# A change to a kernel

A Trainium2 kernel in Tile for eight cores. Each change is traced through the code before it is run; then its result is given, and at the end why.

## The inputs

The reference program's inputs, by name, type and shape, before any split over the cores:

~~~text
x: bfloat16 [2, 2048, 512]
ctx_1024: bfloat16 [2, 77, 512]
cond_1024: bfloat16 [2, 512]
L0_xcond_Wq: bfloat16 [512, 512]
L0_xcond_bq: bfloat16 [512]
L0_xcond_Wkv: bfloat16 [512, 1024]
L0_xcond_bkv: bfloat16 [1024]
L0_xcond_Wp: bfloat16 [512, 512]
L0_xcond_bp: bfloat16 [512]
L0_xcond_Wss_q: bfloat16 [512, 1024]
L0_xcond_bss_q: bfloat16 [1024]
L0_xcond_Wss_kv: bfloat16 [512, 1024]
L0_xcond_bss_kv: bfloat16 [1024]
L1_xcond_ada_w: bfloat16 [512, 3072]
L1_xcond_ada_b: bfloat16 [3072]
L1_xcond_qkv_w: bfloat16 [512, 1536]
L1_xcond_qkv_b: bfloat16 [1536]
L1_xcond_self_o_w: bfloat16 [512, 512]
L1_xcond_self_o_b: bfloat16 [512]
L1_xcond_norm2_g: bfloat16 [512]
L1_xcond_norm2_b: bfloat16 [512]
L1_xcond_q_w: bfloat16 [512, 512]
L1_xcond_q_b: bfloat16 [512]
L1_xcond_kv_w: bfloat16 [512, 1024]
L1_xcond_kv_b: bfloat16 [1024]
L1_xcond_cross_o_w: bfloat16 [512, 512]
L1_xcond_cross_o_b: bfloat16 [512]
L1_xcond_mlp_w1: bfloat16 [512, 2048]
L1_xcond_mlp_b1: bfloat16 [2048]
L1_xcond_mlp_w2: bfloat16 [2048, 512]
L1_xcond_mlp_b2: bfloat16 [512]
~~~

## The kernel

This version passes the check below. Parts that the changes do not touch are left out, as marked.

~~~python
from contextlib import ExitStack
import concourse.bass as bass
import concourse.tile as tile
from concourse import mybir
from concourse.masks import make_identity
BF = mybir.dt.bfloat16
F32 = mybir.dt.float32
AF = mybir.ActivationFunctionType
ALU = mybir.AluOpType
AX = mybir.AxisListType
GROUPS = [list(range(8))]
INV = 32 ** -0.5
ALL = ("core_a", "core_b", "hbm")
VEC_ROWS = [
    ("L0_xcond_bss_q", 8),
    ("L0_xcond_bss_kv", 8),
    ("L1_xcond_ada_b", 24),
    ("L0_xcond_bq", 4),
    ("L0_xcond_bkv", 8),
    ("L1_xcond_qkv_b", 12),
    ("L1_xcond_norm2_g", 4),
    ("L1_xcond_norm2_b", 4),
# ... lines 23 to 26 left out
def input_shard_spec():
    return {
        "x": (None, ALL, None),
        "L0_xcond_Wss_q": (None, ALL),
        "L0_xcond_Wss_kv": (None, ALL),
        "L1_xcond_ada_w": (None, ALL),
    }
def kernel(tc, ins, outs):
    with ExitStack() as ctx:
        build(tc, ins, outs, ctx)
def build(tc, ins, outs, ctx):
    nc = tc.nc
    out = outs[0]
    I = {k.replace("L0_xcond_", "a_").replace("L1_xcond_", "b_"): v for k, v in ins.items()}
    def pool(name, bufs=1, **kw):
        return ctx.enter_context(tc.tile_pool(name=name, bufs=bufs, **kw))
# ... lines 43 to 46 left out
    opool = pool("opool", bufs=2)
    arena = pool("arena")
    KB = 1024
    SPLIT = 35 * KB
    lo, hi = [0], [SPLIT]
    def at(cursor, shape, dtype, name, bufs=1):
        n = 1
        for d in shape[1:]:
            n *= d
        n *= 2 if dtype == BF else 4
        n = (n + 31) // 32 * 32
        off = cursor[0]
        cursor[0] += n * bufs
        assert cursor is not lo or cursor[0] <= SPLIT, (name, cursor[0])
        def make():
            return arena.tile(shape, dtype, offset=off, tag=name, name=name, bufs=bufs)
        return make
    def order(later, first, sync=False):
        cls = mybir.DependencyClass.Sync if sync else mybir.DependencyClass.NoSync
        tc.add_manual_dep(
            getattr(later, "ins", later),
            getattr(first, "ins", first).name,
            mybir.DependencyInfo(cls, mybir.DependencyReason.DATA),
            reason="issue order",
        )
        return later
    ident = const.tile([128, 128], BF, name="ident")
    make_identity(nc, ident[:])
    kb_t, v33_t = {}, {}
    for name in "ab":
# ... lines 77 to 79 left out
        else:
            kb_t[name] = const.tile([128, 4, 2, 308], BF, name="Kblk_b")
            v33_t[name] = const.tile([128, 2, 16, 33], BF, name="v33_b")
# ... lines 83 to 85 left out
    headmask = const.tile([128, 4], F32, name="headmask")
# ... lines 87 to 89 left out
    def load_w(name, cursor=None, after=None):
        w = I[name]
        shape = [128, w.shape[0] // 128, w.shape[1]]
        t = at(cursor, shape, BF, f"w_{name}")() if cursor else const.tile(shape, BF, name=f"w_{name}")
        ld = nc.sync.dma_start(out=t[:], in_=w[:, :].rearrange("(k p) n -> p k n", p=128))
        if after is not None:
            order(ld, after, sync=True)
        return t
    cst = const.tile([8, 128], BF, name="cst")
    nc.scalar.dma_start(out=cst[:], in_=ins["cond_1024"][:, :].rearrange("b (k p) -> (b k) p", p=128))
    x_sb = at(lo, [128, 4, 512], BF, "x_sb")()
    ctx_sb = const.tile([128, 2, 512], BF, name="ctx_sb")
# ... lines 102 to 123 left out
    neghalf = const.tile([128, 4], F32, name="neghalf")
    nc.gpsimd.memset(neghalf[:], -0.5)
    psum_a = tc.tile_pool(name="psA", bufs=8, space=bass.MemoryType.PSUM)
    psA = psum_a.__enter__()
    pe_us = [0.0]
    def mm(o_, lhsT, rhs, **kw):
        n = 1
        for d in rhs.shape[1:]:
            n *= d
        pe_us[0] += max(n, 52) / 1950
        return nc.tensor.matmul(o_, lhsT=lhsT, rhs=rhs, **kw)
    def transpose(o_, i_):
        n = i_.shape[0]
        pe_us[0] += 128 / 1950
        nc.tensor.transpose(o_, i_, ident[:n, :n])
    pe_order = tc.manual_schedule(engines={mybir.EngineType.PE})
    pe_order.__enter__()
    def keep_warm(pp, n, tag="g"):
        ps = pp.tile([128, 512], F32, tag=tag, name="warm")
        for _ in range(n):
            mm(
                ps[:], lhsT=ident[:], rhs=kb_t["b"][:].rearrange("p c b t -> p (c b t)")[:, 0:512], start=True, stop=True
            )
    cps = psA.tile([128, 8], BF, tag="g", name="cps0")
    transpose(cps[:], cst[:, :])
    th = const.tile([128, 8], F32, name="th")
    sT = const.tile([128, 2, 4], BF, name="sT")
# ... lines 151 to 154 left out
    mps = psA.tile([128, 5, 2], F32, tag="g", name="mps")
    for j in range(5):
        w, c0 = ((wss_q, 0), (wss_kv, 0), (adaw, 0), (adaw, 1), (adaw, 2))[j]
        for k in range(4):
            mm(
                mps[:, j, :], lhsT=w[:, k, 128 * c0 : 128 * c0 + 128], rhs=sT[:, :, k], start=k == 0, stop=k == 3
            )
    mymod = const.tile([128, 10], F32, name="mymod")
    nc.scalar.activation(mymod[:], mps[:].rearrange("p j b -> p (j b)"), AF.Copy, scale=0.5)
    evmod = const.tile([128, 8, 10], F32, name="evmod")
# ... lines 165 to 171 left out
    wp = load_w("a_Wp", hi, after=sent)
    order(x_load[1](), sent, sync=True)
    every_q = [const.tile([128, 8, 256], BF, name=f"every_q{b}") for b in range(2)]
    every_k = [const.tile([128, 8, 128], BF, name=f"every_k{b}") for b in range(2)]
    wqk_in = const.tile([128, 4, 1024], BF, name="wqk_in")[:]
    wqk = at(hi, [128, 4, 1024], BF, "wqk")()
    wv = at(hi, [128, 4, 512], BF, "wv")()
    qkvw_in = I["b_qkv_w"][:, :].rearrange("(k p) n -> p k n", p=128)
    order(nc.sync.dma_start(out=wqk_in, in_=qkvw_in[:, :, 0:1024]), sent, sync=True)
    order(nc.sync.dma_start(out=wv[:], in_=qkvw_in[:, :, 1024:1536]), sent, sync=True)
    ow = load_w("b_self_o_w", after=sent)
    kvw = load_w("b_kv_w", after=sent)
    cow = load_w("b_cross_o_w", after=sent)
    q2w = load_w("b_q_w", after=sent)
    def bcast(name, cursor=None):
        t = at(cursor, [128, 512], BF, f"bc_{name}")() if cursor else const.tile([128, 512], BF, name=f"bc_{name}")
        ld = nc.gpsimd.dma_start(out=t[:], in_=I[name][:].partition_broadcast(128))
        order(ld, sent)
        return t
# ... lines 191 to 193 left out
    b2_bc = bcast("b_mlp_b2")
    keep_warm(psA, 5)
    vps = psA.tile([128, 128], BF, tag="g", name="vps")
    transpose(vps[:, :nrows], st[:nrows, :])
    vecs = const.tile([128, nrows], F32, name="vecs")
    nc.vector.tensor_copy(vecs[:], vps[:, :nrows])
    vecb = const.tile([128, nrows], BF, name="vecb")
    nc.gpsimd.tensor_copy(vecb[:], vecs[:])
    def col(name, i=0, n=1):
        return vecs[:, offs[name] + i : offs[name] + i + n]
    qkb = const.tile([128, 8], F32, name="qkb")
    for qk in range(2):
        for s2 in range(2):
            i0 = offs["b_qkv_b"] + 4 * qk
            nc.gpsimd.tensor_copy(
                qkb[64 * qk : 64 * qk + 64, :].rearrange("p (c s) -> p s c", s=2)[:, s2, :],
                vecs[64 * s2 : 64 * s2 + 64, i0 : i0 + 4],
            )
    mb = const.tile([128, 8, 5], F32, name="mb")
# ... lines 213 to 218 left out
    M = const.tile([128, 8, 5, 2], F32, name="M")
    nc.vector.tensor_tensor(
        M[:],
        evmod[:].rearrange("p r (j b) -> p r j b", b=2),
        mb[:].unsqueeze(3).to_broadcast([128, 8, 5, 2]),
        ALU.add,
    )
    Mb = const.tile([128, 8, 5, 2], BF, name="Mb")
# ... lines 227 to 232 left out
    def stats(xin, mv, n):
        s6 = small.tile([128, 6], F32, tag="s6", name="s6")
        order(nc.vector.bn_stats(s6[:n, :], xin), stats_after[0])
        nc.vector.bn_aggr(mv, s6[:n, :])
    def rstd(mv, n, m, eps):
        ve = small.tile([128, 4], F32, tag="ve", name="ve")
        nc.vector.tensor_scalar_add(ve[:n, :m], mv[:n, :m, 1], eps)
        rs = small.tile([128, 4], F32, tag="rs", name="rs")
        last_rs[0] = nc.gpsimd.tensor_tensor(rs[:n, :m], ve[:n, :m], neghalf[:n, :m], ALU.pow)
        return rs
    def layernorm(xin, n, eps, tag):
        mv = small.tile([128, 4, 2], F32, tag="mv", name="mv")
        stats(xin, mv[:n, 0, :], n)
        rs = rstd(mv, n, 1, eps)
        xn = work.tile([128, 512], BF, tag="xn_" + tag, name="xn")
        nc.vector.tensor_scalar(
            out=xn[:n, :], in0=xin, scalar1=mv[:n, 0, 0:1], scalar2=rs[:n, 0:1], op0=ALU.subtract, op1=ALU.mult
        )
        return xn
    xn_mk = at(hi, [128, 512], BF, "xn", bufs=4)
    def ln_pair(xs, eps, act):
        mv = small.tile([128, 4, 2], F32, tag="mv4", name="mv4")
# ... lines 255 to 257 left out
        nm = small.tile([128, 4], F32, tag="nm", name="nm")
        nc.vector.scalar_tensor_tensor(
            out=nm[:, 0:2], in0=mv[:, 0:2, 0], scalar=-1.0, in1=rs[:, 0:2], op0=ALU.mult, op1=ALU.mult
        )
        res = []
        for w in range(2):
            xn = xn_mk()
            if w and act:
                nc.scalar.activation(xn[:], xs(w), AF.Identity, bias=nm[:, w : w + 1], scale=rs[:, w : w + 1])
            else:
                nc.vector.tensor_scalar(
                    out=xn[:], in0=xs(w), scalar1=rs[:, w : w + 1], scalar2=nm[:, w : w + 1], op0=ALU.mult, op1=ALU.add
                )
            res.append(xn)
        return res
    def pair_T(xn, pp, act, warm=0):
        if act:
            pss = [pp.tile([128, 2, 2, 128], BF, tag="g", name="pairT") for _ in range(2)]
        else:
            whole = pp.tile([128, 4, 2, 128], BF, tag="g", name="pairT")
            pss = [whole[:, 0:2, :, :], whole[:, 2:4, :, :]]
        for w in range(2):
            for c in range(4):
                transpose(pss[c // 2][:, c % 2, w, :], xn[w][:, c * 128 : (c + 1) * 128])
            if w == 0 and warm:
                keep_warm(pp, warm)
        return pss
    def pair_modulate(dst, pss, scale, shift, act):
        for c in range(4):
            src = pss[c // 2][:, c % 2, :, :].rearrange("p w t -> p (w t)")
            if c >= 2 and act:
                nc.scalar.activation(dst(c), src, AF.Identity, bias=shift(c), scale=scale(c))
            else:
                nc.vector.tensor_scalar(
                    out=dst(c), in0=src, scalar1=scale(c), scalar2=shift(c), op0=ALU.mult, op1=ALU.add
                )
    def to_channels(xn, ps_pool, act=False, scale=None, shift=None):
        hT = work.tile([128, 4, 128], BF, tag="hT", name="hT")
        n = 2 if act else 4
        for c0 in range(0, 4, n):
            ps = ps_pool.tile([128, n, 128], BF, tag="g", name="tps")
            for c in range(n):
                transpose(ps[:, c, :], xn[:, (c0 + c) * 128 : (c0 + c + 1) * 128])
            if scale is None:
                (nc.scalar.copy if c0 else nc.vector.tensor_copy)(hT[:, c0 : c0 + n, :], ps[:])
                continue
            for c in range(n):
                k = c0 + c
                if c0:
                    nc.scalar.activation(hT[:, k, :], ps[:, c, :], AF.Identity, bias=shift(k), scale=scale(k))
                else:
                    nc.vector.tensor_scalar(
                        out=hT[:, k, :], in0=ps[:, c, :], scalar1=scale(k), scalar2=shift(k), op0=ALU.mult, op1=ALU.add
                    )
        return hT
    def ctx_T(src_tok, cT, pp, mod=None):
        for b in range(2):
            ps = pp.tile([128, 4, 128], BF, tag="g", name="cps")
            for c in range(4):
                transpose(ps[:, c, :77], src_tok[b][:77, c * 128 : (c + 1) * 128])
            if mod is None:
                nc.vector.tensor_copy(cT[:, :, b, :], ps[:, :, :77])
            else:
                for c in range(4):
                    if b:
                        nc.scalar.activation(
                            cT[:, c, b, :], ps[:, c, :77], AF.Identity, bias=mod(4 + c, b), scale=mod(c, b)
                        )
                    else:
                        nc.vector.tensor_scalar(
                            out=cT[:, c, b, :],
                            in0=ps[:, c, :77],
                            scalar1=mod(c, b),
                            scalar2=mod(4 + c, b),
                            op0=ALU.mult,
                            op1=ALU.add,
                        )
        return cT
    def ctx_k(cT, w, kbias, name, pp, late=None):
        kb = kb_t[name]
        def fill(c, b, ps):
            nc.vector.scalar_tensor_tensor(
                out=kb[:, c, b, :].rearrange("p (h t) -> p h t", h=4),
                in0=ps[:, b, :].unsqueeze(1).to_broadcast([128, 4, 77]),
                scalar=vecs[:, offs[kbias] + c : offs[kbias] + c + 1],
                in1=headmask[:].unsqueeze(2).to_broadcast([128, 4, 77]),
                op0=ALU.add,
                op1=ALU.mult,
            )
        for c in range(4):
            ps = pp.tile([128, 2, 77], F32, tag="g", name="kps")
            for k in range(4):
                mm(
                    ps[:], lhsT=w[:, k, c * 128 : (c + 1) * 128], rhs=cT[:, k, :, :], start=k == 0, stop=k == 3
                )
            fill(c, 0, ps)
            if late is None:
                fill(c, 1, ps)
            else:
                late.append(lambda c=c, ps=ps: fill(c, 1, ps))
            yield
    def ctx_v(cT, w, name, pp, act):
        v33 = v33_t[name]
        for b in range(2):
            ps = pp.tile([128, 512], F32, tag="g", name="vps2")
            for k in range(4):
                mm(
                    ps[:77, :], lhsT=cT[:, k, b, :], rhs=w[:, k, 512:1024], start=k == 0, stop=k == 3
                )
            cp = nc.scalar.copy if act else nc.vector.tensor_copy
            cp(v33[:77, b, :, 0:32], ps[:77, :].rearrange("p (h d) -> p h d", d=32))
            yield
    def softmax(qT, kb, b, pp, act=False):
        ss = work.tile([128, 16, 77], BF, tag="ss", name="ss")
        P = work.tile([128, 16, 77], BF, tag="P", name="P")
        for c in range(4):
            sp = pp.tile([128, 4, 77], F32, tag="g", name="sps")
            mm(
                sp[:].rearrange("p a b -> p (a b)"), lhsT=qT(c), rhs=kb[:, c, b, :], start=True, stop=True
            )
            mx = small.tile([128, 4], F32, tag="mx", name="mx")
            nc.vector.tensor_reduce(mx[:], sp[:], AX.X, ALU.max)
            if act and c % 2:
                nmx = small.tile([128, 4], F32, tag="nmx", name="nmx")
# ... lines 382 to 384 left out
                        P[:, 4 * c + h, :], sp[:, h, :], AF.Exp, scale=INV, bias=nmx[:, h : h + 1]
                    )
            else:
                nc.vector.tensor_tensor(
                    ss[:, 4 * c : 4 * c + 4, :], sp[:], mx[:].unsqueeze(2).to_broadcast([128, 4, 77]), ALU.subtract
                )
                if act:
                    nc.scalar.activation(P[:, 4 * c : 4 * c + 4, :], ss[:, 4 * c : 4 * c + 4, :], AF.Exp, scale=INV)
                elif c % 2:
                    nc.scalar.activation(
                        P[:, 4 * c - 4 : 4 * c + 4, :], ss[:, 4 * c - 4 : 4 * c + 4, :], AF.Exp, scale=INV
                    )
            if c % 2:
                yield
        return P
    def p_transposed(P, pp, act):
        PT = work.tile([128, 16, 128], BF, tag="PT", name="PT")
        for half in range(2):
            tp = pp.tile([128, 8, 128], BF, tag="g", name="ptps")
            for h in range(8):
                transpose(tp[:77, h, :], P[:, 8 * half + h, :])
            cp = nc.scalar.copy if act is True or (act == "half" and half) else nc.vector.tensor_copy
            cp(PT[:77, 8 * half : 8 * half + 8, :], tp[:77, :, :])
            yield
        return PT
    def apply_v(PT, v33, b, pp):
        O = work.tile([128, 16, 32], BF, tag="O", name="O")
        for half in range(2):
            op = pp.tile([128, 8, 33], F32, tag="g", name="ops")
            for h in range(8):
                mm(
                    op[:, h, :],
                    lhsT=PT[:77, 8 * half + h, :],
                    rhs=v33[:77, b, 8 * half + h, :],
                    start=True,
                    stop=True,
                )
            rl = small.tile([128, 8], F32, tag="rl", name="rl")
            nc.vector.reciprocal(rl[:], op[:, :, 32])
            nc.vector.tensor_tensor(
                O[:, 8 * half : 8 * half + 8, :], op[:, :, 0:32], rl[:].unsqueeze(2).to_broadcast([128, 8, 32]), ALU.mult
            )
            yield
        return O
    def proj(lT, w, pp):
        ps = pp.tile([128, 512], F32, tag="g", name="pps")
        for k in range(4):
            mm(ps[:], lhsT=lT(k), rhs=w[:, k, :], start=k == 0, stop=k == 3)
        return ps
    def run(gen):
        while True:
            try:
                next(gen)
            except StopIteration as e:
                return e.value
    def v_bias_row(t, name, w, bc, pp):
        off = offs[name] + {"b_qkv_b": 8}.get(name, 4)
        ps = pp.tile([128, 512], F32, tag="g", name="vbps")
        for k in range(4):
            mm(
                ps[:], lhsT=vecb[:, off + k : off + k + 1].to_broadcast([128, 128]), rhs=w[:, k, :], start=k == 0, stop=k == 3
            )
        nc.vector.tensor_tensor(t[:], ps[:], bc[:], ALU.add)
        return t
    x1 = const.tile([128, 4, 512], F32, name="x1")
    every_v = const.tile([128, 2, 8, 132], BF, name="every_v")
# ... lines 451 to 456 left out
    row0_mk = at(lo, [128, 512], F32, "row_a")
    keep_warm(psA, 8)
    xns = [ln_pair(lambda w: x_sb[:, w, :], 1e-5, True)]
    cn = [layernorm(ctx_sb[:77, b, :], 77, 1e-5, "x") for b in range(2)]
    hTb, qTb, mine_v = {}, {}, {}
    def modulate0(b, pp, act):
        hTb[b] = hTb_mk[b]()
        pair_modulate(
            lambda c: hTb[b][:, c, :], pair_T(xns[b], pp, act), lambda c: mod_q(c, b), lambda c: mod_q(4 + c, b), act
        )
    def qproj0(b, pp, act):
        qT = qTb[b] = qTb_mk[b]()
        for cp in range(2):
            ps = pp.tile([128, 2, 256], F32, tag="g", name="qps")
            for c2 in range(2):
                c = 2 * cp + c2
                for k in range(4):
                    mm(
                        ps[:, c2, :], lhsT=wq[:, k, c * 128 : (c + 1) * 128], rhs=hTb[b][:, k, :], start=k == 0, stop=k == 3
                    )
            c = 2 * cp
            if act and cp:
                for c2 in range(2):
                    nc.scalar.activation(qT[:, c + c2, :], ps[:, c2, :], AF.Identity, bias=col("a_bq", c + c2))
            else:
                nc.vector.tensor_tensor(
                    qT[:, c : c + 2, :], ps[:], col("a_bq", c, 2).unsqueeze(2).to_broadcast([128, 2, 256]), ALU.add
                )
            yield
    def alltoall(whole, *pairs):
        with tc.collective(replica_groups=GROUPS, shared_outs=whole, sems=1) as cc:
            (recv,) = cc.sems
            inc = 0
            for dst, src in pairs:
                inc += cc.remote_dma_broadcast_einops(dst, src, remote_sem=recv, rearrange="R p S c -> S p R c")
            cc.wait_inc(recv, inc, acquire=whole)
            return cc.last_trigger
    late_k, xn1 = [], []
    def ln_tile(xin, eps, act):
        mv = small.tile([128, 4, 2], F32, tag="mv", name="mv")
# ... lines 497 to 499 left out
        if act:
            nm = small.tile([128, 4], F32, tag="nm", name="nm")
            nc.vector.scalar_tensor_tensor(
                out=nm[:, 0:1], in0=mv[:, 0, 0:1], scalar=-1.0, in1=rs[:, 0:1], op0=ALU.mult, op1=ALU.mult
            )
            nc.scalar.activation(xn[:], xin, AF.Identity, bias=nm[:, 0:1], scale=rs[:, 0:1])
        else:
            nc.vector.tensor_scalar(
                out=xn[:], in0=xin, scalar1=mv[:, 0, 0:1], scalar2=rs[:, 0:1], op0=ALU.subtract, op1=ALU.mult
            )
        return xn
    def block0(b, pp, act):
# ... lines 512 to 516 left out
        for w in range(2):
            if b == 0 and w == 0:
                yield from ctx_v(cT0, wkv, "a", pp, act)
            Ps.append((yield from softmax(qcol(w), kb_t["a"], b, pp, act)))
            if b == 0 and w == 1:
                row0 = v_bias_row(row0_mk(), "a_bkv", wp, bp_bc, pp)
                for t in range(4):
                    nc.gpsimd.tensor_tensor(x1[:, t, :], x_sb[:, t, :], row0[:], ALU.add)
        for f in late_k:
            f()
        late_k.clear()
        for w in range(2):
            if act and w == 0:
                keep_warm(pp, 3)
            PTs.append((yield from p_transposed(Ps[w], pp, "half" if act else False)))
            Os.append((yield from apply_v(PTs[w], v33_t["a"], b, pp)))
        yield
        pss = pair_T([O_[:].rearrange("p h d -> p (h d)") for O_ in Os], pp, act)
        OT = arena_OT[b]()
        for h in range(2):
            (nc.scalar.copy if act and h else nc.vector.tensor_copy)(
                OT[:, 2 * h : 2 * h + 2, :].rearrange("p c t -> p (c t)"), pss[h][:].rearrange("p c w t -> p (c w t)")
            )
        if act:
            keep_warm(pp, 2)
        yield
        yield
        for w in range(2):
# ... lines 545 to 547 left out
            if act:
                xn1.append(ln_tile(x1[:, t, :], 1e-6, w))
            yield
        xn = xn1 if act else ln_pair(lambda w: x1[:, 2 * b + w, :], 1e-6, act)
        if act:
            keep_warm(pp, 7)
        yield 4
        hT = hTall_mk[b]()
# ... lines 556 to 560 left out
        if act:
            keep_warm(pp, 2)
        mine = mine_qk_mk[b]()
        for rp in range(4):
            ps = pp.tile([128, 2, 256], F32, tag="g", name="qkps")
            for i in range(2):
                for k in range(4):
                    mm(
                        ps[:, i, :],
                        lhsT=wqk[:, k, 256 * rp + 128 * i : 256 * rp + 128 * i + 128],
# ... lines 571 to 574 left out
            r = 2 * rp
            if act and rp % 2:
                for i in range(2):
                    nc.scalar.activation(mine[:, r + i, :], ps[:, i, :], AF.Identity, bias=qkb[:, r + i : r + i + 1])
            else:
                stats_after[0] = nc.vector.tensor_tensor(
                    mine[:, r : r + 2, :], ps[:], qkb[:, r : r + 2].unsqueeze(2).to_broadcast([128, 2, 256]), ALU.add
                )
            yield
# ... lines 584 to 590 left out
        for w in range(2):
            ps = proj(lambda k: hT[:, k, 128 * w : 128 * w + 128], wv[:], pp)
            cp = nc.scalar.copy if act and w else nc.vector.tensor_copy
            cp(mine_v[b][:, :, w, :, 0:32], ps[:].rearrange("p (s h d) -> p s h d", s=8, h=2))
            yield
# ... lines 596 to 599 left out
    for b in range(2):
        mine_v[b] = mine_v_mk[b]()
        nc.gpsimd.memset(mine_v[b][:, :, :, :, 32:33], 1.0)
    for k in range(4):
        nc.gpsimd.tensor_copy(
            wqk[:, k, :].rearrange("p (r q c) -> p q r c", q=2, c=64),
            wqk_in[:, k, :].rearrange("p (q r c) -> p q r c", q=2, c=64),
        )
    modulate0(0, psA, True)
    keep_warm(psA, 2)
    cT0 = ctx_T(cn, cT0_mk(), psA, mod=mod_kv)
    run(block0(0, psA, True))
    pe_order.__exit__(None, None, None)
    psum_a.__exit__(None, None, None)
    def psum(name, bufs):
        return ctx.enter_context(
            tc.tile_pool(name=name, bufs=bufs, space=bass.MemoryType.PSUM, reuse_waits="tile")
        )
    SIZES = (3, 2)
    ps_sc = psum("ps_sc", 1)
    ps_acc = psum("ps_acc", 1)
    ps_g = psum("ps_g", 2)
    pw = [SPLIT]
    PW = {}
    for name, shape, dt, bufs in (
        ("t1", [128, 512], F32, 2),
        ("x2", [128, 512], F32, 2),
        ("x3", [128, 512], F32, 2),
        ("xb", [128, 512], F32, 2),
        ("gh", [128, 4, 128], BF, 2),
        ("gs", [128, 4, 128], BF, 2),
        ("y", [128, 512], BF, 2),
        ("every", [128, 8, 256], BF, 2),
        ("gT", [128, 16, 128], BF, 2),
    ):
        PW[name] = at(pw, shape, dt, "pw_" + name, bufs)
    assert pw[0] <= hi[0], (pw[0], hi[0])
    wm = [0]
    w1_mk = at(wm, [128, 4, 2048], BF, "w1")
    w2_mk = at(wm, [128, 16, 512], BF, "w2")
    assert wm[0] <= SPLIT
    W = {}
    def load_mlp():
        W[1], W[2] = w1_mk(), w2_mk()
        for k in range(4):
            nc.sync.dma_start(out=W[1][:, k, :], in_=I["b_mlp_w1"][128 * k : 128 * k + 128, :])
            yield
            yield
        for k in range(4):
            nc.sync.dma_start(
                out=W[2][:, 4 * k : 4 * k + 4, :],
                in_=I["b_mlp_w2"][512 * k : 512 * k + 512, :].rearrange("(k p) n -> p k n", p=128),
            )
            yield
            yield
    g_msa, g_half, gb2 = [], [], []
    row2 = const.tile([128, 512], F32, name="row2")
    def gate_rows(ps, c0, b):
        for c in range(4):
            mm(
                ps[:, 128 * c : 128 * c + 128],
                lhsT=Mb[:, (c0 + c) // 3, 2 + (c0 + c) % 3, b : b + 1].to_broadcast([128, 128]),
                rhs=ident[:],
                start=True,
                stop=True,
            )
    def prep():
        row1 = v_bias_row(const.tile([128, 512], F32, name="row1"), "b_qkv_b", ow, so_bc, ps_g)
        yield
        yield
        for b in range(2):
            ps = ps_g.tile([128, 512], F32, tag="g", name="gps")
            gate_rows(ps, 8, b)
            g = const.tile([128, 512], F32, name=f"gmsa{b}")
            nc.vector.tensor_copy(g[:], ps[:])
            g_msa.append(g)
            gr = const.tile([128, 512], BF, name=f"gr{b}")
            nc.vector.tensor_tensor(gr[:], ps[:], row1[:], ALU.mult)
            grs.append(gr)
            yield
            yield
        cT1 = ctx_T([ctx_sb[:, 0, :], ctx_sb[:, 1, :]], const.tile([128, 4, 2, 77], BF, name="cT_b"), ps_g)
        yield
        for _ in ctx_k(cT1, kvw, "b_kv_b", "b", ps_g):
            yield
            yield
        for _ in ctx_v(cT1, kvw, "b", ps_g, False):
            yield
            yield
        v_bias_row(row2, "b_kv_b", cow, co_bc, ps_g)
        yield
        for b in range(2):
            ps = ps_g.tile([128, 512], F32, tag="g", name="gps")
            gate_rows(ps, 20, b)
            g = const.tile([128, 512], F32, name=f"ghalf{b}")
            nc.vector.tensor_scalar_mul(g[:], ps[:], 0.5)
            g_half.append(g)
            t2 = const.tile([128, 512], F32, name=f"gb2{b}")
            nc.vector.tensor_tensor(t2[:], ps[:], b2_bc[:], ALU.mult)
            gb2.append(t2)
            yield
            yield
    grs, b1_done, gelu_on, in_mlp = [], [], [], []
    def block0_b1():
        yield
        xns.append(ln_pair(lambda w: x_sb[:, 2 + w, :], 1e-5, False))
        modulate0(1, ps_g, False)
        yield
        yield from block0(1, ps_g, False)
        b1_done.append(True)
    def gelu_tanh(gT, ps, mg):
        h = PW["gh"]()
        nc.vector.tensor_tensor(
            h[:], ps[:], col("b_mlp_b1", 4 * mg, 4).unsqueeze(2).to_broadcast([128, 4, 128]), ALU.add
        )
        z = PW["gs"]()
        nc.vector.tensor_mul(z[:], h[:], h[:])
        nc.vector.scalar_tensor_tensor(
            out=z[:], in0=z[:], scalar=1.0 / 0.044715, in1=h[:], op0=ALU.add, op1=ALU.mult
        )
        nc.scalar.activation(z[:], z[:], AF.Tanh, scale=0.7978845608028654 * 0.044715)
        nc.vector.scalar_tensor_tensor(
            out=gT[:, 4 * mg : 4 * mg + 4, :], in0=z[:], scalar=1.0, in1=h[:], op0=ALU.add, op1=ALU.mult
        )
    def gather_out(y, t, c0, n):
        b = t // 2
        if t == 3:
            h = 2 if c0 else 0
            every = kvw[:, h : h + 2, :].rearrange("p a (b c) -> p (a b) c", c=256)
        else:
            every = PW["every"]()[:]
        with tc.collective(replica_groups=GROUPS, shared_outs=[every], sems=1) as cc:
            (recv,) = cc.sems
            inc = cc.remote_dma_broadcast_einops(
                every, y[:, c0 : c0 + n], remote_sem=recv, repeat="R p f -> S p R f"
            )
            cc.wait_inc(recv, inc, acquire=[every])
        nc.sync.dma_start(
            out=out[b].rearrange("(r w t) c -> w t r c", r=8, w=2)[t % 2][:, :, c0 : c0 + n], in_=every
        )
    def wait(n):
        yield n
    class TailBanks:
        def __init__(self):
            self.n = 0
        def tile(self, shape, dtype, tag, name):
            self.n += 1
            return ps_sc.tile(shape, dtype, tag=f"sc{self.n % 2}", name=name)
    def post(t, orecv, tail):
        b = t // 2
        pp = TailBanks() if tail else ps_g
        yield from wait(5)
        OT = to_channels(orecv[:].rearrange("p r c -> p (r c)"), pp, bool(last_post))
        yield from wait(2)
        ps = proj(lambda k: OT[:, k, :], ow, pp)
        t1 = PW["t1"]()
        nc.vector.tensor_tensor(t1[:], ps[:], g_msa[b][:], ALU.mult)
        x2 = PW["x2"]()
        nc.vector.tensor_tensor(x2[:], t1[:], x1[:, t, :], ALU.add)
        xn = layernorm(x2[:], 128, 1e-6, "x")
        xp2 = PW["xb"]()
        order(nc.gpsimd.tensor_tensor(xp2[:], x2[:], row2[:], ALU.add), last_rs[0])
        yield from wait(5)
        hT = to_channels(xn, pp, bool(last_post), lambda c: col("b_norm2_g", c), lambda c: col("b_norm2_b", c))
        yield from wait(2)
        qT = work.tile([128, 4, 128], BF, tag="qT", name="qT")
        n = 2 if last_post else 4
        for c0 in range(0, 4, n):
            ps = pp.tile([128, n, 128], F32, tag="g", name="qps")
            for c in range(n):
                for k in range(4):
                    mm(
                        ps[:, c, :],
                        lhsT=q2w[:, k, (c0 + c) * 128 : (c0 + c + 1) * 128],
# ... lines 774 to 780 left out
            else:
                nc.vector.tensor_tensor(
                    qT[:, 0:n, :], ps[:], col("b_q_b", 0, n).unsqueeze(2).to_broadcast([128, n, 128]), ALU.add
                )
        yield from wait(2)
        P = yield from softmax(lambda c: qT[:, c, :], kb_t["b"], b, pp, bool(last_post))
        if tail:
            pre = small.tile([128, 1], F32, tag="ve", name="pre")
            nc.scalar.activation(pre[:], P[:, 15, 76:77], AF.Gelu_apprx_tanh)
            gelu_on.append(True)
        yield from wait(2)
        PT = yield from p_transposed(P, pp, "half" if last_post else False)
        O = yield from apply_v(PT, v33_t["b"], b, pp)
        yield
        OT = to_channels(O[:].rearrange("p h d -> p (h d)"), pp, bool(last_post))
        yield from wait(2)
        ps = proj(lambda k: OT[:, k, :], cow, pp)
        x3 = PW["x3"]()
        nc.vector.tensor_tensor(x3[:], ps[:], xp2[:], ALU.add)
        xn = layernorm(x3[:], 128, 1e-6, "x")
        xp3 = PW["xb"]()
        order(nc.gpsimd.tensor_tensor(xp3[:], x3[:], gb2[b][:], ALU.add), last_rs[0])
        yield from wait(5)
        hT = to_channels(xn, pp, bool(last_post), lambda c: ada(16 + c, b), lambda c: ada(12 + c, b))
        yield from wait(2)
        if tail:
            in_mlp.append(True)
        while last_post and not gelu_on:
            yield
        gT = PW["gT"]()
        native = bool(gelu_on)
        again = 0 if tail else 1
        for mg in range(4):
            ps = pp.tile([128, 4, 128], F32, tag="g", name="m1ps")
            for m in range(4):
                mm_ = 4 * mg + m
                for k in range(4):
                    mm(
                        ps[:, m, :],
                        lhsT=W[1][:, k, 128 * mm_ : 128 * mm_ + 128],
                        rhs=hT[:, k, :],
                        start=k == 0,
# ... lines 823 to 836 left out
        for c0 in (0, 256):
            n = 256
            ps = pp.tile([128, n], F32, tag="g", name="m2ps")
            for m in range(16):
                if m % 4 == 3:
                    yield again
                mm(ps[:], lhsT=gT[:, m, :], rhs=W[2][:, m, c0 : c0 + n], start=m == 0, stop=m == 15)
            nc.vector.scalar_tensor_tensor(
                out=t3[:, c0 : c0 + n],
                in0=ps[:],
                scalar=2.0 if native else 1.0,
                in1=g_half[b][:, c0 : c0 + n],
                op0=ALU.mult,
                op1=ALU.mult,
            )
            nc.vector.tensor_tensor(y[:, c0 : c0 + n], t3[:, c0 : c0 + n], xp3[:, c0 : c0 + n], ALU.add)
            gather_out(y, t, c0, n)
    RATE = 0.22
    tasks, sleep, last_post = [], {}, []
    clock, credit = [0], [0.0]
    def add_task(g):
        tasks.append(g)
        sleep[id(g)] = 0
    add_task(load_mlp())
    add_task(block0_b1())
    add_task(prep())
    def advance(g):
        before = pe_us[0]
        r = next(g, StopIteration)
        if r is StopIteration:
            tasks.remove(g)
            return None
        sleep[id(g)] = clock[0] + (1 if r is None else r)
        return pe_us[0] - before
    def step(rate=RATE):
        clock[0] += 1
        credit[0] = min(credit[0] + rate, 1.0)
        for g in list(tasks):
            if credit[0] > 0 and sleep[id(g)] <= clock[0]:
                credit[0] -= advance(g) or 0.0
    def send_o(t, osbs, safe=False):
        if t == 0 and not safe:
            for b in range(2):
                for w in range(2):
                    nc.gpsimd.tensor_tensor(x1[:, 2 * b + w, :], x1[:, 2 * b + w, :], grs[b][:], ALU.add)
        orecv = opool.tile([128, 8, 64], BF, tag="orecv", name="orecv")
        with tc.collective(replica_groups=GROUPS, shared_outs=[orecv[:]], sems=1) as cc:
            (recv,) = cc.sems
            tot = 0
            for s2 in range(2):
                for i in range(4):
                    p0 = 64 * s2 + 16 * i
                    tot += cc.remote_dma_broadcast_einops(
                        orecv[p0 : p0 + 16, :, :],
                        osbs[s2][:, i, :, :].rearrange("p h d -> p (h d)"),
                        remote_sem=recv,
                        rearrange="R (S t) c -> S t R c",
                    )
            cc.wait_inc(recv, tot, acquire=[orecv[:]])
        if safe:
            run(post(t, orecv, False))
            return
        add_task(post(t, orecv, t == 3))
        if t == 3:
            last_post.append(tasks[-1])
            add_task(check_sums())
    sums = const.tile([128, 8, 4, 2], F32, name="sums")
    flags = const.tile([128, 8], F32, name="flags")
    flag_i = const.tile([128, 1], mybir.dt.int32, name="flag_i")
    ones = const.tile([128, 1], F32, name="ones")
    nc.vector.memset(ones[:], 1.0)
    def check_sums():
        bad = const.tile([128, 64], F32, name="bad")
        flat = sums[:].rearrange("p s i h -> p (s i h)")
        nc.vector.tensor_scalar(out=bad[:], in0=flat, scalar1=1e30, scalar2=None, op0=ALU.is_gt)
        nc.vector.scalar_tensor_tensor(
            out=bad[:], in0=flat, scalar=1e-30, in1=bad[:], op0=ALU.is_lt, op1=ALU.add
        )
        mine = small.tile([128, 1], F32, tag="ve", name="mybad")
# ... lines 916 to 922 left out
        for _ in range(14):
            yield
        ps = ps_g.tile([1, 8], F32, tag="g", name="flagps")
        nc.tensor.matmul(ps[:], lhsT=ones[:], rhs=flags[:], start=True, stop=True)
        total = small.tile([1, 1], F32, tag="ve", name="total")
        nc.vector.tensor_reduce(total[:], ps[:], AX.X, ALU.add)
        nc.vector.tensor_scalar_min(total[:], total[:], 1.0)
        nc.vector.tensor_copy(flag_i[0:1, :], total[:])
    def safe_strip(t, s2):
        b = t // 2
        q0 = 128 * (t % 2) + 64 * s2
        osb = opool.tile([128, 4, 2, 32], BF, tag="osb", name="osb")
        acc = ps_acc.tile([128, 4, 2, 33], F32, tag="acc", name="acc")
        for i in range(4):
            qs = work.tile([128, 128], BF, tag="xn_x", name="qs")
# ... lines 938 to 940 left out
            for hh in range(2):
                halves = []
                mx = small.tile([128, 2], F32, tag="ve", name="smx")
                for h in range(2):
                    sc = ps_sc.tile([128, 2, 512], F32, tag=f"sc{h}", name="sc")
                    r = slice(64 * h + 32 * hh, 64 * h + 32 * hh + 32)
                    for j in range(2):
                        nc.tensor.matmul(
                            sc[:, j, :],
                            lhsT=qs[r, :],
                            rhs=every_k[b][r, 4 * j : 4 * j + 4, :].rearrange("p r c -> p (r c)"),
                            start=True,
                            stop=True,
                        )
                    nc.vector.tensor_reduce(mx[:, h : h + 1], sc[:].rearrange("p j c -> p (j c)"), AX.X, ALU.max)
                    halves.append(sc)
                nm = small.tile([128, 1], F32, tag="ve", name="snm")
                nc.vector.tensor_tensor(nm[:], mx[:, 0:1], mx[:, 1:2], ALU.max)
                nc.vector.tensor_scalar_mul(nm[:], nm[:], -INV)
                for h in range(2):
                    p = ppool.tile([128, 2, 512], BF, tag=f"p{h}", name="p")
                    nc.scalar.activation(p[:], halves[h][:], AF.Exp, scale=INV, bias=nm[:, 0:1])
                    tp = ps_g.tile([128, 8, 128], BF, tag="g", name="tp")
                    for c in range(8):
                        nc.tensor.transpose(tp[:, c, :], p[:, c // 4, 128 * (c % 4) : 128 * (c % 4) + 128], ident[:])
                    pT = work.tile([128, 8, 128], BF, tag="PT", name="pT")
                    nc.vector.tensor_copy(pT[:], tp[:])
                    for c in range(8):
                        v0 = 66 * h + 33 * hh
                        nc.tensor.matmul(
                            acc[:, i, hh, :],
                            lhsT=pT[:, c, :],
                            rhs=every_v[:, b, c, v0 : v0 + 33],
                            start=(i == 0 and hh == 0 and h == 0 and c == 0),
                            stop=(i == 3 and hh == 1 and h == 1 and c == 7),
                            skip_group_check=True,
                        )
        rl = small.tile([128, 4, 2], F32, tag="rls", name="rls")
        nc.vector.reciprocal(rl[:], acc[:, :, :, 32])
        nc.vector.tensor_tensor(
            osb[:], acc[:, :, :, 0:32], rl[:].unsqueeze(3).to_broadcast([128, 4, 2, 32]), ALU.mult
        )
        return osb
    accs, osbs = {}, []
    def av(blk, p):
        t, s2, g, w2, hh = blk
        b = t // 2
        first, last = (g, w2, hh) == (0, 0, 0), (g, w2, hh) == (7, 1, 1)
        if first:
            accs[0] = ps_acc.tile([128, 4, 2, 33], F32, tag="acc", name="acc")
        acc = accs[0]
        v0 = 66 * w2 + 33 * hh
        for i in range(4):
            nc.tensor.matmul(
                acc[:, i, hh, :],
                lhsT=p[:, 128 * i : 128 * i + 128],
                rhs=every_v[:, b, g, v0 : v0 + 33],
                start=first and i == 0,
                stop=last and i == 3,
                skip_group_check=True,
            )
        if last:
            nc.vector.tensor_copy(sums[:, 2 * t + s2, :, :], acc[:, :, :, 32])
            rl = small.tile([128, 4, 2], F32, tag="rls", name="rls")
            nc.vector.reciprocal(rl[:], acc[:, :, :, 32])
            osb = opool.tile([128, 4, 2, 32], BF, tag="osb", name="osb")
            nc.vector.tensor_tensor(
                osb[:], acc[:, :, :, 0:32], rl[:].unsqueeze(3).to_broadcast([128, 4, 2, 32]), ALU.mult
            )
            osbs.append(osb)
            if s2 == 1:
                send_o(t, osbs[-2:])
    blocks = [
        (t, s2, g, w2, hh)
        for t in range(4)
        for s2 in range(2)
        for g in range(8)
        for w2 in range(2)
        for hh in range(2)
    ]
    queue = []
    def drain(n):
        while len(queue) > n:
            for job in queue.pop(0):
                av(*job)
    with tc.manual_schedule(engines={mybir.EngineType.PE}):
        step(2.0)
        step(2.0)
        pos = n = 0
        while pos < len(blocks):
            size = SIZES[n % 2]
            unit = blocks[pos : pos + size]
            pos += len(unit)
            while unit[-1][0] == 2 and not b1_done:
                step(2.0)
            sc = ps_sc.tile([128, size, 512], F32, tag=f"sc{n % 2}", name="sc")
            p = ppool.tile([128, size, 512], BF, tag=f"p{n % 2}", name="p")
            n += 1
            for j, (t, s2, g, w2, hh) in enumerate(unit):
                b = t // 2
                r = slice(64 * w2 + 32 * hh, 64 * w2 + 32 * hh + 32)
                q0 = 128 * (t % 2) + 64 * s2
                nc.tensor.matmul(
                    sc[:, j, :],
                    lhsT=every_k[b][r, g, :],
                    rhs=every_q[b][r, :, q0 : q0 + 64].rearrange("p r (i t) -> p i r t", i=4),
                    start=True,
                    stop=True,
                )
            m = len(unit)
            nc.scalar.activation(p[:, 0:m, :], sc[:, 0:m, :], AF.Exp, scale=INV)
            queue.append([(blk, p[:, j, :]) for j, blk in enumerate(unit)])
            drain(2)
            step(RATE * size)
        drain(0)
        while tasks:
            clock[0] += 1
            left = 1.0
            for g in sorted(tasks, key=lambda g: (g is not last_post[0]) ^ bool(in_mlp)):
                while left > 0 and g in tasks and sleep[id(g)] <= clock[0]:
                    left -= advance(g) or 0.0
            if left > 0.27 and (len(tasks) > 1 or not gelu_on):
                keep_warm(ps_acc, int(left / 0.263), tag="acc")
    bad = nc.values_load(flag_i[0:1, 0:1], min_val=0, max_val=1)
    with tc.If(bad > 0):
        for t in range(4):
            send_o(t, [safe_strip(t, 0), safe_strip(t, 1)], safe=True)
~~~

## The check

Each version is built for the chip and then run in the instruction-level simulator with its race detector on. The run must end, and the outputs must be finite and agree with the reference within bounds. A version can fail by a data race, a semaphore race, a deadlock, NaN or inf, wrong values, a read of memory that it has not written, or a refusal by the build. The simulator fills memory that was never written with NaN and refuses most reads of bytes that still belong to an earlier tile. Tile gives a tile its slot at its first write; tiles of one tag take their slots in the order in which the code first writes them, while other ready work may be reordered; a deadlock over slots is found when the kernel is built.

## Change 1, to the kernel above

~~~diff
--- before.py
+++ after.py
@@ -394,7 +394,7 @@
                     nc.scalar.activation(
                         P[:, 4 * c - 4 : 4 * c + 4, :], ss[:, 4 * c - 4 : 4 * c + 4, :], AF.Exp, scale=INV
                     )
-            if c % 2:
+            if c % 2 or not act:
                 yield
         return P
     def p_transposed(P, pp, act):
@@ -678,6 +678,7 @@
             grs.append(gr)
             yield
             yield
+    def prep_context():
         cT1 = ctx_T([ctx_sb[:, 0, :], ctx_sb[:, 1, :]], const.tile([128, 4, 2, 77], BF, name="cT_b"), ps_g)
         yield
         for _ in ctx_k(cT1, kvw, "b_kv_b", "b", ps_g):
@@ -698,7 +699,8 @@
             nc.vector.tensor_tensor(t2[:], ps[:], b2_bc[:], ALU.mult)
             gb2.append(t2)
             yield
-            yield
+        prep_done.append(True)
+    prep_done = []
     grs, b1_done, gelu_on, in_mlp = [], [], [], []
     def block0_b1():
         yield
@@ -749,6 +751,8 @@
         b = t // 2
         pp = TailBanks() if tail else ps_g
         yield from wait(5)
+        while not prep_done:
+            yield
         OT = to_channels(orecv[:].rearrange("p r c -> p (r c)"), pp, bool(last_post))
         yield from wait(2)
         ps = proj(lambda k: OT[:, k, :], ow, pp)
@@ -852,6 +856,8 @@
             nc.vector.tensor_tensor(y[:, c0 : c0 + n], t3[:, c0 : c0 + n], xp3[:, c0 : c0 + n], ALU.add)
             gather_out(y, t, c0, n)
     RATE = 0.22
+    FLOOR = 0.3
+    accs, osbs = {}, []
     tasks, sleep, last_post = [], {}, []
     clock, credit = [0], [0.0]
     def add_task(g):
@@ -860,6 +866,8 @@
     add_task(load_mlp())
     add_task(block0_b1())
     add_task(prep())
+    prep_task = prep_context()
+    add_task(prep_task)
     def advance(g):
         before = pe_us[0]
         r = next(g, StopIteration)
@@ -871,9 +879,21 @@
     def step(rate=RATE):
         clock[0] += 1
         credit[0] = min(credit[0] + rate, 1.0)
+        spent = 0.0
         for g in list(tasks):
+            if g is prep_task and not b1_done:
+                continue
             if credit[0] > 0 and sleep[id(g)] <= clock[0]:
-                credit[0] -= advance(g) or 0.0
+                c = advance(g) or 0.0
+                credit[0] -= c
+                spent += c
+        if spent < FLOOR:
+            n = int((FLOOR - spent) / 0.13)
+            if n:
+                ps = ps_g.tile([128, 512], F32, tag="g", name="fill")
+                for _ in range(n):
+                    mm(ps[:, 0:256], lhsT=ident[:], rhs=kb_t["b"][:].rearrange("p c b t -> p (c b t)")[:, 0:256],
+                       start=True, stop=True)
     def send_o(t, osbs, safe=False):
         if t == 0 and not safe:
             for b in range(2):
@@ -981,13 +1001,12 @@
             osb[:], acc[:, :, :, 0:32], rl[:].unsqueeze(3).to_broadcast([128, 4, 2, 32]), ALU.mult
         )
         return osb
-    accs, osbs = {}, []
     def av(blk, p):
         t, s2, g, w2, hh = blk
         b = t // 2
         first, last = (g, w2, hh) == (0, 0, 0), (g, w2, hh) == (7, 1, 1)
         if first:
-            accs[0] = ps_acc.tile([128, 4, 2, 33], F32, tag="acc", name="acc")
+            accs[0] = ps_acc.tile([128, 4, 2, 33], F32, tag="acc", name="acc")[:]
         acc = accs[0]
         v0 = 66 * w2 + 33 * hh
         for i in range(4):
@@ -1000,12 +1019,14 @@
                 skip_group_check=True,
             )
         if last:
-            nc.vector.tensor_copy(sums[:, 2 * t + s2, :, :], acc[:, :, :, 32])
+            done = opool.tile([128, 4, 2, 33], F32, tag="done", name="done")
+            nc.vector.tensor_copy(done[:], acc)
+            nc.gpsimd.tensor_copy(sums[:, 2 * t + s2, :, :], done[:, :, :, 32])
             rl = small.tile([128, 4, 2], F32, tag="rls", name="rls")
-            nc.vector.reciprocal(rl[:], acc[:, :, :, 32])
+            nc.vector.reciprocal(rl[:], done[:, :, :, 32])
             osb = opool.tile([128, 4, 2, 32], BF, tag="osb", name="osb")
             nc.vector.tensor_tensor(
-                osb[:], acc[:, :, :, 0:32], rl[:].unsqueeze(3).to_broadcast([128, 4, 2, 32]), ALU.mult
+                osb[:], done[:, :, :, 0:32], rl[:].unsqueeze(3).to_broadcast([128, 4, 2, 32]), ALU.mult
             )
             osbs.append(osb)
             if s2 == 1:
@@ -1026,6 +1047,7 @@
     with tc.manual_schedule(engines={mybir.EngineType.PE}):
         step(2.0)
         step(2.0)
+        keep_warm(ps_g, 6)
         pos = n = 0
         while pos < len(blocks):
             size = SIZES[n % 2]
@@ -1050,7 +1072,7 @@
             m = len(unit)
             nc.scalar.activation(p[:, 0:m, :], sc[:, 0:m, :], AF.Exp, scale=INV)
             queue.append([(blk, p[:, j, :]) for j, blk in enumerate(unit)])
-            drain(2)
+            drain(3)
             step(RATE * size)
         drain(0)
         while tasks:
~~~

### Trace

1. The diff in order.
 - `softmax`: a yield after every c when `act` is false.
 - `prep` is split; `prep_context` holds cT1, ctx_k, ctx_v, row2 and the g_half rows, then appends to `prep_done`.
 - `post`: holds until `prep_done`.
 - `accs, osbs` move up; `FLOOR` is new.
 - `prep_task` is added, and `step` skips it until `b1_done`.
 - `step`: when `spent < 0.3`, up to two 256-column matmuls go into a `ps_g` tile, tag "g", named "fill".
 - `av`: `accs[0]` is an AP; `done` (opool, [128,4,2,33] F32) takes the accumulator; gpsimd copies the sums.
 - `keep_warm(ps_g, 6)` before the block loop; `drain(2)` becomes `drain(3)`.

2. The `av` end. `nc.vector.tensor_copy(done[:], acc)` reads one PSUM operand and writes fp32 SBUF. `nc.gpsimd.tensor_copy(sums..., done[:, :, :, 32])` has both operands in SBUF, which matters because the Trainium skill's PSUM page gives GpSimd no PSUM access. `done` is fully written before any reader, and the reciprocal reads the same 33rd column. At 1056 bytes times two slots the growth is small. This closes.

3. PSUM total: sc0 3 banks, sc1 2, acc 1 (1056 bytes), "g" 2, together 8. The diff adds no tag, so the fill tile competes for the two "g" slots.

4. Does `drain(3)` starve `p`? Iteration n writes p(n), then `av` runs unit n-3. The bufs of `ppool` are left out. With two per tag, p(n) reuses the slot of n-4, read in iteration n-1. With one, exp(n) waits for av(n-2), on the PE after scores n+1; those need only exp(n-1) to have left its sc slot. That chain leads backwards, so no cycle.

5. What does the fill read? `kb_t["b"]` columns 0:256, part of what the early `keep_warm(psA, 5)` already reads in 0:512; its initialisation lies in left-out lines. The later `fill(c, b, ps)` writes in ctx_k are ordered against these reads by Tile.

6. Is x1 of batch 1 normalised before `send_o(0)` adds `grs`? Block 63 is in unit 25, so its `av` now runs in iteration 28. `block0_b1` starts at the two early steps; taking two qproj yields, softmax takes 8 trips, transposes and apply_v 8, then the projections. With credits of 0.66 and 0.44 this puts `ln_pair` near iteration 25 or 26. The margin is thin and lines 512 to 516 are left out, but delayed prep work frees credit, and no printed line shows the order reversed. Both `grs` entries exist by about iteration 5.

7. When do the posts run? `block0_b1` has the 4-step sleep, the qk and v work left, so `b1_done` comes near iteration 42, and at latest at `while unit[-1][0] == 2 and not b1_done`, unit 51. `prep_context` then has 1 + 8 + 4 + 1 + 2 yields, so `prep_done` comes some 16 or more steps later, near iteration 60. `post(0)` was added at 28 and `post(1)` near 54. Both stand in `while not prep_done: yield` or finish their first sleep by then, and are let go within a few steps of one another. Before the change they were about 26 units apart.

8. Is `orecv`, with two slots, a cycle? `orecv` of t=2 is received near iteration 79; both earlier ones are transposed soon after 60. Even when late, the receive does not sit on the PE queue. This closes.

9. Do two posts hold "g" slots over a yield? Most stages write and evacuate their bank before yielding. The second MLP product does not: `ps = pp.tile([128, n], F32, tag="g", name="m2ps")`, then `if m % 4 == 3: yield again` before the matmuls of m=3, 7, 11, 15. With `again = 1` the accumulator stays open over four yields, and its only reader comes after m=15. For t < 3, `pp` is `ps_g`. One such post holds one slot. Lines 823 to 836, inside the first MLP product, are left out, so whether it also yields with an open bank is not settled.

10. Can two be open together? A four-matmul piece costs 4 × 256 / 1950 = 0.525. From credit 0, a three-block step gives 0.66; `post(0)` takes 0.525 and leaves 0.135, still positive, so `post(1)` advances too and leaves -0.39. The sleeps of 5 and 2 steps in earlier stages let `post(1)` keep almost level. From iteration 60 to the last unit, near 102, both posts pass through the MLP, with `post(2)` joining near 79. An overlap of two open accumulators is thus the expected course.

11. Now the fill. Take that state with credit -0.39. A two-block step gives 0.05, and one post runs for 0.525, so `spent` is 0.525 and no fill comes. Credit is -0.475; the next 0.66 gives 0.185, and one more piece leaves -0.34. When a 0.44 increment meets credit below -0.44, nobody runs, `spent` is 0, and `n = int(0.3 / 0.13)` is 2. The fill's first matmul then asks for a third "g" slot while two m2ps are open.

12. What frees a slot? Only the vector reads after m=15 of one m2ps. Those matmuls come later in the code, and `with tc.manual_schedule(engines={mybir.EngineType.PE})` keeps PE order. The fill waits for a bank, and the matmuls that release it stand behind the fill: a cycle the build finds. `post(2)` asking for any "g" tile at such a moment closes the same cycle without a fill. The parent's staggered posts had no filler and mostly one open accumulator.

13. The final loop does not call `step`, so no fill comes there, and its `keep_warm` uses `ps_acc`. The yields on `prep_done` end, since `prep_task` is itself in `tasks`.

14. Forecast: the accumulator copy, queue depth and sums close. The leading fault is a slot deadlock on `ps_g` tag "g", with two posts released together and a filler needing a third bank in fixed PE order. It rests on an estimated schedule with some lines left out, so it is likely rather than certain; wrong values through step 6 rank well behind.

Verdict before the run: it deadlocks (chance of passing: 36 in 100).

### Result

The version deadlocked.

~~~text
concourse.bass_interp.DeadlockException: Deadlock detected!
Tile pw_xb_3064 (needed by I-3065, InstTensorTensor from kernel.py::765) is waiting for a slot of tag 'pw_xb' (without tag= or offset=, a tile's tag is its name) of pool 'arena' (bufs=2); all of that tag's slots are held by pw_xb_2925, pw_xb_2958.
Tile fill_3207 (needed by I-3208, InstMatmult from kernel.py::134) is waiting for a slot of tag 'g' of pool 'ps_g' (bufs=2); all of that tag's slots are held by m1ps_3171, m1ps_3181.
If the tiles on a line above must be live at the same time, raise bufs= for their tag or give some of them another tag.
If tiles on the same bytes must be live at the same time, give one of them other bytes, for example with offset= or a larger ring window.
Core 0, ins I-3209, InstMatmult from kernel.py::134 deadlocked waiting for instruction I-3208, InstMatmult from kernel.py::134 to start in instruction I-3209
Core 0, ins I-3212, InstMatmult from kernel.py::1065 deadlocked waiting for instruction I-3209, InstMatmult from kernel.py::134 to start in instruction I-3212
Core 0, ins I-3213, InstMatmult from kernel.py::1065 deadlocked waiting for instruction I-3212, InstMatmult from kernel.py::1065 to start in instruction I-3213
Core 0, ins I-3214, InstMatmult from kernel.py::1065 deadlocked waiting for instruction I-3213, InstMatmult from kernel.py::1065 to start in instruction I-3214
Core 0, ins I-3215, InstActivation from kernel.py::1073 deadlocked waiting for instruction I-3212, InstMatmult from kernel.py::1065 to complete in instruction I-3215
Core 0, ins I-3215, InstActivation from kernel.py::1073 deadlocked waiting for instruction I-3214, InstMatmult from kernel.py::1065 to complete in instruction I-3215
Core 0, ins I-3216, InstMatmult from kernel.py::1013 deadlocked waiting for instruction I-3214, InstMatmult from kernel.py::1065 to start in instruction I-3216
Core 0, ins I-3217, InstMatmult from kernel.py::1013 deadlocked waiting for instruction I-3216,
~~~

## Trying a fix

Steps 10 to 12 found it. fill_3207 needs a third "g" bank; m1ps_3171 and m1ps_3181 stand fewer than 16 matmuls apart, so banks open across yields, as step 9 suspected. pw_xb_3064 waits likewise (likely post(2)). Repair: two live posts, one non-tail MLP. The message is cut.

~~~diff
--- before.py
+++ after.py
@@ -701,5 +701,5 @@
             yield
         prep_done.append(True)
-    prep_done = []
+    prep_done, posts_done = [], []
     grs, b1_done, gelu_on, in_mlp = [], [], [], []
     def block0_b1():
@@ -752,5 +752,5 @@
         pp = TailBanks() if tail else ps_g
         yield from wait(5)
-        while not prep_done:
+        while not prep_done or len(posts_done) < t - 1:
             yield
         OT = to_channels(orecv[:].rearrange("p r c -> p (r c)"), pp, bool(last_post))
@@ -810,5 +810,7 @@
         if tail:
             in_mlp.append(True)
-        while last_post and not gelu_on:
+        while t < 3 and len(posts_done) < t:
+            yield
+        while t == 2 and last_post and not gelu_on:
             yield
         gT = PW["gT"]()
@@ -856,4 +858,5 @@
             nc.vector.tensor_tensor(y[:, c0 : c0 + n], t3[:, c0 : c0 + n], xp3[:, c0 : c0 + n], ALU.add)
             gather_out(y, t, c0, n)
+        posts_done.append(t)
     RATE = 0.22
     FLOOR = 0.3
~~~

One open MLP bank leaves one "g" slot for the fill, and two live posts hold at most two pw_xb tiles. The gates end: post(1) no longer waits for gelu_on, the tail waits for post(1), post(2) for both. In the safe path four posts are finished. Risks are the left-out bufs, posts crowding the final loop, and the thin margin of step 6 for x1. The slot counts outweigh these. Chance of passing: 73 in 100.

The patched version passed the check.

The patched version passed, which bears out the open banks and the gates. It was not run on a chip. The patch cures the fault and keeps the filler. It gives up overlap: post 2 starts only after one post has finished, the tail after two, and the MLPs of posts 0 to 2 no longer overlap each other. No run tested the start gate or the changed `gelu_on` wait apart from the MLP gate. More `pw_xb` slots would meet only the `pw_xb` wait, not the one for a `g` bank. "post(2) for both" holds only if `last_post` is set when post 2 tests it. That `m1ps` yields rested on left-out lines.

## Why change 1 failed

One `m1ps` takes 4 × 4 = 16 matmuls, and a post issues all of them before it opens its next, so two unfinished ones belong to two posts. Under `manual_schedule` the PE keeps code order. While both are open, the fill's request for a third bank of the two-slot tag `g` therefore waits for matmuls that stand behind the fill. The rule comes from the code and the message. Before the change no filler asked for a bank of `ps_g`, and by the trace's estimate the posts started about 26 units apart.

On a chip. The build stops while the instructions are being ordered, so no program exists and nothing reaches a chip.

The trace in hindsight. The forecast was right. Steps 9 to 12 decided it: released posts, an accumulator open over a yield, a filler asking for a third `g` slot in fixed PE order.

Step 11's "two m2ps are open" did not come about: the message names two `m1ps`. Step 12's "Only the vector reads after m=15 of one m2ps" follows from that state; in the reported one a slot is freed only after the last matmul of one `m1ps`. Step 9 had left open whether `m1ps` yields with its bank open; the id spacing settles that it does. Step 7 rested on left-out lines of `block0`, but the joint release fits the message.

The trace did not count `xb`, on whose two slots a third tile was waiting. No run shows whether that wait would deadlock alone. Step 6's worry, `grs` added to `x1` before batch 1 is normalised, concerns lines that are the same in the patched version, which met the bounds.

To carry over. When several generator tasks can be live together under a fixed PE order, count the accumulators that they can leave open over a yield against the slots of their PSUM tag, and add every other request for that tag, such as a filler's. A change that releases tasks together or adds a request calls for a new count. Count the other tags that the tasks hold over a yield as well.
